# First raw-Bass version of a gated cross-attention block with a routed top-1 expert FFN: hand-pipelined batches on five engines, then expert tiles driven by a token list

A Trainium2 kernel in raw Bass, reviewed for correctness before it was run.

## The reference

~~~python
import numpy as np
import jax
import jax.numpy as jnp
def _softmax(x, axis=-1):
    return jax.nn.softmax(x, axis=axis)
def _gelu(x):
    return jax.nn.gelu(x, approximate=True)
def _silu(x):
    return jax.nn.silu(x)
def _sigmoid(x):
    return jax.nn.sigmoid(x)
def _layernorm(x, axis=-1, eps=1e-05):
    m = jnp.mean(x, axis=axis, keepdims=True)
    v = jnp.var(x, axis=axis, keepdims=True)
    return (x - m) / jnp.sqrt(v + eps)
def _scatter_add(tgt, idx, src, axis=0):
    return tgt.at[idx].add(src)
def _segment_sum(src, seg, n):
    return jax.ops.segment_sum(src, seg, n)
kernel_name = 'mk_flamingo_gated_d1_seqx_r4_30bc59'
def setup_inputs(seed: int=0):
    np.random.seed(seed)
    _w = jnp.asarray
    def _rec_inputs():
        import jax
        import jax.numpy as jnp
        _rk = jax.random.key(seed)
        x = -0.000125 + 0.9999 * jax.random.normal(jax.random.fold_in(_rk, 1), (32, 112, 512), jnp.float32)
        _lenS = 112 - jax.random.randint(jax.random.fold_in(_rk, 7), (32,), 0, max(1, 112 // 4) + 1, jnp.int32)
        _lenS2 = 375 - jax.random.randint(jax.random.fold_in(_rk, 8), (32,), 0, max(1, 375 // 4) + 1, jnp.int32)
        _ctx_2048P = jax.random.normal(jax.random.fold_in(_rk, 11), (32, 16, 512), jnp.float32)
        _ctx_2048c = jax.random.dirichlet(jax.random.fold_in(_rk, 511), 0.3 * jnp.ones((16,), jnp.float32), (32, 375))
        _ctx_2048t = jnp.einsum('bsk,bkd->bsd', _ctx_2048c, _ctx_2048P)
        _ctx_2048t = _ctx_2048t * jax.lax.rsqrt(jnp.mean(jnp.square(_ctx_2048t)) + 1e-12) * 0.953939
        ctx_2048 = -0.000514642 + 1.00011 * (_ctx_2048t + 0.3 * jax.random.normal(jax.random.fold_in(_rk, 611), (32, 375, 512), jnp.float32))
        _validS = jnp.arange(112)[None, :] < _lenS[:, None]
        _validS2 = jnp.arange(375)[None, :] < _lenS2[:, None]
        _causal = jnp.tril(jnp.ones((112, 112), dtype=bool))
        mask_BxS2_bk0 = jnp.logical_not(jnp.broadcast_to(_validS2[:, :], (32, 375)))
        _g = jax.random.normal(jax.random.fold_in(_rk, 9001), (2, 1), jnp.float32)
        _g = jnp.sign(_g) * jnp.maximum(jnp.abs(_g), 1.0) + (_g == 0) * 1.0
        g_xattn = _g[0]
        g_ffn = _g[1]
        return (x, ctx_2048, mask_BxS2_bk0, g_xattn, g_ffn)
    x, ctx_2048, mask_BxS2_bk0, g_xattn, g_ffn = _rec_inputs()
    def _L0_xattn_setup():
        import jax, jax.numpy as jnp
        import numpy as np
        key = jax.random.key(seed)
        k1, k2, k3 = jax.random.split(key, 3)
        B, S, D, M = (8, 512, 512, 128)
        hidden_states = jax.random.normal(k1, (B, S, D), dtype=jnp.float32)
        memory_tokens = jax.random.normal(k2, (B, M, D), dtype=jnp.float32)
        memory_mask = jax.random.randint(k3, (B, M), 0, 2).astype(jnp.bool_)
        return {'hidden_states': hidden_states, 'memory_tokens': memory_tokens, 'memory_mask': memory_mask}
    _L0_xattn_all = _L0_xattn_setup()
    _L0_xattn_in = {k: v for k, v in _L0_xattn_all.items() if k in ()}
    del _L0_xattn_all
    def _L0_ffn_setup():
        import jax, jax.numpy as jnp
        import numpy as np
        B, S, H, E = (4, 512, 512, 8)
        key = jax.random.key(seed)
        k1, k2, k3 = jax.random.split(key, 3)
        x = jax.random.normal(k1, (B, S, H), dtype=jnp.float32)
        Wg = jax.random.normal(k2, (H, E), dtype=jnp.float32) * 0.02
        W = jax.random.normal(k3, (E, H, H), dtype=jnp.float32) * 0.02
        b = jnp.zeros((E, H), dtype=jnp.float32)
        return {'x': x, 'Wg': Wg, 'W': W, 'b': b}
    _L0_ffn_all = _L0_ffn_setup()
    _L0_ffn_in = {k: v for k, v in _L0_ffn_all.items() if k in ('Wg', 'W', 'b')}
    del _L0_ffn_all
    return {'x': x, 'ctx_2048': ctx_2048, 'mask_BxS2_bk0': mask_BxS2_bk0, 'g_xattn': g_xattn, 'g_ffn': g_ffn, 'L0_ffn_Wg': _L0_ffn_in['Wg'], 'L0_ffn_W': _L0_ffn_in['W'], 'L0_ffn_b': _L0_ffn_in['b']}
def reference(x, ctx_2048, mask_BxS2_bk0, g_xattn, g_ffn, L0_ffn_Wg, L0_ffn_W, L0_ffn_b):
    import jax
    import jax.numpy as jnp
    def _L0_xattn_ref(hidden_states, memory_tokens, memory_mask):
        import jax, jax.numpy as jnp
        import numpy as np
        B, S, D = hidden_states.shape
        scale = 1.0 / jnp.sqrt(jnp.asarray(D, hidden_states.dtype))
        scores = jnp.einsum('bsd,bmd->bsm', hidden_states, memory_tokens) * scale
        neg_inf = jnp.asarray(-1e+30, scores.dtype)
        scores = jnp.where(memory_mask[:, None, :], scores, neg_inf)
        attn = jax.nn.softmax(scores, axis=-1)
        readout = jnp.einsum('bsm,bmd->bsd', attn, memory_tokens)
        valid_b = jnp.any(memory_mask, axis=-1)
        out = jnp.where(valid_b[:, None, None], readout, jnp.zeros_like(readout))
        return out
    def _L0_ffn_ref(x, Wg, W, b):
        import jax, jax.numpy as jnp
        import numpy as np
        B, S, H, E = (4, 512, 512, 8)
        logits = jnp.einsum('bsh,he->bse', x, Wg)
        probs = jax.nn.softmax(logits, axis=-1)
        idx = jnp.argmax(probs, axis=-1)
        onehot = jax.nn.one_hot(idx, E, dtype=x.dtype)
        combine = onehot * probs
        y = jnp.einsum('bsh,ehd->bsed', x, W) + b
        out = jnp.einsum('bsed,bse->bsd', y, combine)
        return out
    x = x + jnp.tanh(g_xattn[0]) * _L0_xattn_ref(_layernorm(x, axis=-1), ctx_2048, mask_BxS2_bk0)
    x = x + jnp.tanh(g_ffn[0]) * _L0_ffn_ref(_layernorm(x, axis=-1), L0_ffn_Wg, L0_ffn_W, L0_ffn_b)
    return x
_drawn_inputs = setup_inputs
def setup_inputs(seed=0):
    import zlib
    import numpy as np
    out = dict(_drawn_inputs(seed))
    spreads = {'L0_ffn_b': (0.0, 0.409)}
    factors = {}
    for name, (base, spread) in spreads.items():
        noise = np.random.default_rng([zlib.crc32(name.encode()), seed]).standard_normal(out[name].shape)
        drawn = base * np.exp(spread * noise) if base else spread * noise
        out[name] = jnp.asarray(drawn.astype(out[name].dtype))
    for name, factor in factors.items():
        out[name] = (out[name] * factor).astype(out[name].dtype)
    return out
~~~

## The kernel

A first version; none has passed the check yet.

The kernel normalises each of 32 batches, attends over a masked context with fp32 matmuls, and adds the gated readout to x. A second norm and a gate choose one expert per token, and each token is filed in a DRAM list by expert, with its scale and norm constants. A second phase walks 35 tiles of 128 list rows, gathers the tokens, multiplies by the resident expert weights and scatters the results. Every engine runs the same software pipeline with its own stage offsets, unrolled at both ends with a `Fori` in the middle, and semaphores order all hand-offs.

~~~python
from contextlib import ExitStack
import concourse.bass as bass
from concourse import mybir
F32 = mybir.dt.float32
BF16 = mybir.dt.bfloat16
I32 = mybir.dt.int32
U32 = mybir.dt.uint32
U8 = mybir.dt.uint8
ALU = mybir.AluOpType
ACT = mybir.ActivationFunctionType
AX = mybir.AxisListType
P = 128
EPS = 1e-5
MASKED = -float(2**104)
TURN = 4
class Stage:
    def __init__(self, eng, name, shift):
        self.eng, self.reg = eng, eng.alloc_register(name)
        eng.reg_mov(self.reg, TURN + shift + 1)
    def number(self, j):
        return j.at + 1 if j.turn is None else self.eng.snap(self.reg)
    def begin(self, j):
        if j.turn is not None:
            self.eng.reg_add(self.reg, self.reg, 1)
class Count:
    def __init__(self, at, turn=None):
        self.at, self.turn = at, turn
    def plus(self, n):
        return Count(self.at + n, self.turn)
    def times(self, factor, more=0):
        if self.turn is None:
            return factor * self.at + more
        return self.turn * (factor * TURN) + (factor * self.at + more)
    def rounds(self, slots):
        if self.turn is None:
            return self.at // slots
        return self.turn * (TURN // slots) + self.at // slots
    def slot(self, slots):
        return self.at % slots
    def at_least(self, n):
        least = self.at if self.turn is None else TURN + self.at
        assert self.turn is None or least >= n
        return least >= n
    def within(self, n):
        return self.turn is not None or 0 <= self.at < n
def run(eng, first, last, body):
    loop_from, loop_to = TURN, last // TURN * TURN - (TURN if last % TURN == 0 else 0)
    loop_to = min(loop_to, (last - 4) // TURN * TURN)
    for n in range(first, loop_from):
        body(Count(n))
    with eng.Fori(1, loop_to // TURN) as turn:
        for at in range(TURN):
            body(Count(at, turn))
    for n in range(loop_to, last):
        body(Count(n))
def build(nc, x, ctx, mask, g_attn, g_ffn, w_gate, w_exp, b_exp, out):
    B, S, D = x.shape
    M = ctx.shape[1]
    E = w_gate.shape[1]
    N = B * S
    KC = D // P
    MC = 3
    MP = M // MC
    SCALE = 1.0 / float(D) ** 0.5
    REGION = 4096
    TILES = (N + E * (P - 1)) // P
    NO_TOKEN = N
    LIST = E * REGION + P
    assert M == MC * MP and MP <= P and REGION >= N + P and B % TURN == 0 and S < P
    x_rows = x.rearrange("b s d -> (b s) d")
    mid = nc.dram_tensor("mid_rows", (N + P, D), F32, kind="Internal").ap()
    lst = nc.dram_tensor("token_list", (LIST, 4), I32, kind="Internal").ap()
    with ExitStack() as stack:
        def sb(name, shape, dt=F32):
            return stack.enter_context(nc.sbuf_tensor(name, shape, dt))
        def ps(name):
            return stack.enter_context(nc.psum_tensor(name, [P, 512], F32))
        def sem(name):
            return stack.enter_context(nc.semaphore(name))
        ident = sb("ident", [P, P])
        ones = sb("ones", [P, P])
        ones_bf = sb("ones_bf", [P, P], BF16)
        before = sb("before", [P, P], BF16)
        half = sb("half", [P, 1])
        eps = sb("eps", [P, 1])
        minus = sb("minus", [P, 1])
        token_ids = sb("token_ids", [P, B], I32)
        rev = sb("rev", [P, E])
        upto = sb("upto", [1, E, E])
        tile_no = sb("tile_no", [1, TILES, E])
        tile_row = sb("tile_row", [1, TILES])
        fill = sb("fill", [P, LIST // P * 4], I32)
        fill_rows = fill[:, :].rearrange("p (r c) -> p r c", c=4)
        zero_row = sb("zero_row", [1, D])
        w_sb = sb("w_sb", [P, E * KC * D])
        wg_sb = sb("wg_sb", [P, KC, E])
        b_raw = sb("b_raw", [E * KC, P])
        b_part = [sb(f"b_part{i}", [E * KC, P], BF16) for i in range(3)]
        b_rest = [sb(f"b_rest{i}", [E * KC, P]) for i in range(2)]
        b3 = sb("b3", [3, E * D], BF16)
        mask_u8 = sb("mask_u8", [B, M], U8)
        mask_add = sb("mask_add", [B, M], BF16)
        mask_row = sb("mask_row", [1, B * M], BF16)
        any_valid = sb("any_valid", [B, 1])
        any_diag = sb("any_diag", [B, B])
        gate_in = sb("gate_in", [P, 2])
        gate_th = sb("gate_th", [P, 2])
        gv = sb("gv", [P, B])
        x_sb = sb("x_sb", [S, 4, D])
        ctx_sb = sb("ctx_sb", [MP, 4, MC, D])
        xn = sb("xn", [S, 2, D])
        xnT = sb("xnT", [P, 2, KC, S])
        ctxT = sb("ctxT", [P, 2, KC, M])
        pr = sb("pr", [S, 2, M])
        prT = sb("prT", [MP, 2, MC, S])
        x2 = sb("x2", [S, 2, D])
        xn2 = sb("xn2", [S, 2, D])
        xn2T = sb("xn2T", [P, KC, S])
        lgT = sb("lgT", [E, S])
        st1 = sb("st1", [S, 2, 6])
        mv1 = sb("mv1", [S, 2, 2])
        ve1 = sb("ve1", [S, 2, 2])
        ln1 = sb("ln1", [S, 2, 2])
        st2 = sb("st2", [S, 2, 6])
        mv2 = sb("mv2", [S, 2, 2])
        ve2 = sb("ve2", [S, 2, 2])
        nmax = sb("nmax", [S, 2])
        nbias = sb("nbias", [S, 2])
        psum_row = sb("psum_row", [S, 2])
        rinv = sb("rinv", [S, 2])
        rscale = sb("rscale", [S, 2])
        lmax = sb("lmax", [S, 1])
        lsh = sb("lsh", [S, 2, E])
        lexp = sb("lexp", [S, E])
        lsum = sb("lsum", [S, 2])
        linv = sb("linv", [S, 1])
        key = sb("key", [S, E])
        kmax = sb("kmax", [S, 1])
        hot = sb("hot", [S, 2, E], BF16)
        acc = sb("acc", [P, E], BF16)
        acc_f = sb("acc_f", [P, E])
        posm = sb("posm", [S, E])
        pos_f = sb("pos_f", [S, 1])
        pos = sb("pos", [S, 4], U32)
        pay = sb("pay", [S, 4, 4])
        pay_i = pay[:, :, :].bitcast(I32)
        cnt_i = sb("cnt_i", [1, E], I32)
        til_i = sb("til_i", [1, E], I32)
        til = sb("til", [1, E])
        cum3 = sb("cum3", [1, E, E])
        cum = sb("cum", [1, E])
        past = sb("past", [1, TILES, E])
        past_cum = sb("past_cum", [1, TILES, E])
        t_start = sb("t_start", [1, TILES])
        t_exp = sb("t_exp", [1, TILES])
        t_tmp = sb("t_tmp", [1, TILES])
        t_base = sb("t_base", [1, TILES])
        tile_base = sb("tile_base", [1, TILES], I32)
        tile_expert = sb("tile_expert", [1, TILES], I32)
        li = sb("li", [P, 4, 4], I32)
        li_f = li[:, :, :].bitcast(F32)
        li_u = li[:, :, :].bitcast(U32)
        rows = sb("rows", [P, 4, D])
        rn = sb("rn", [P, 2, D])
        rnT = sb("rnT", [P, 2, D])
        ctx_ps = [ps("ctx_ps0"), ps("ctx_ps1")]
        score_ps = [ps("score_ps0"), ps("score_ps1")]
        read_ps = ps("read_ps")
        prob_ps = ps("prob_ps")
        xT_ps = ps("xT_ps")
        small_ps = ps("small_ps")
        lgT_ps = small_ps[0:E, 0:S]
        lg_ps = small_ps[0:S, P:P + E]
        rank_ps = small_ps[0:S, P + E:P + 2 * E]
        valid_ps = small_ps[:, 256:256 + B]
        count_ps = small_ps[0:1, 300:300 + E]
        row_ps = [xT_ps, prob_ps]
        y_ps = score_ps
        gate_ld, wg_ld, b_ld, mask_ld = sem("gate_ld"), sem("wg_ld"), sem("b_ld"), sem("mask_ld")
        w_ld = sem("w_ld")
        x_ld = [sem(f"x_ld{i}") for i in range(4)]
        ctx_ld = [sem(f"ctx_ld{i}") for i in range(4)]
        fill_st, zero_st, mask_mv, b_mv = sem("fill_st"), sem("zero_st"), sem("mask_mv"), sem("b_mv")
        mid_st = [sem(f"mid_st{i}") for i in range(2)]
        list_st = [sem(f"list_st{i}") for i in range(4)]
        list_ld = [sem(f"list_ld{i}") for i in range(4)]
        row_ld = [sem(f"row_ld{i}") for i in range(4)]
        out_st = [sem(f"out_st{i}") for i in range(4)]
        const = sem("const")
        fill_ok, zero_ok, mask_ok, b_ok = sem("fill_ok"), sem("zero_ok"), sem("mask_ok"), sem("b_ok")
        set_dve, any_ok, valid_mm, th_ok, gv_ok = (sem(n) for n in ("set_dve", "any_ok", "valid_mm", "th_ok", "gv_ok"))
        st1_ok, mv1_ok, ve1_ok, rs1_ok, nm1_ok, xn_ok = (
            sem(n) for n in ("st1_ok", "mv1_ok", "ve1_ok", "rs1_ok", "nm1_ok", "xn_ok"))
        xnT_mm, xnT_ok = sem("xnT_mm"), sem("xnT_ok")
        ctxT_mm = sem("ctxT_mm")
        ctxT_act, ctxT_dve = sem("ctxT_act"), sem("ctxT_dve")
        score_mm, max_ok, nbias_ok, pr_ok = sem("score_mm"), sem("max_ok"), sem("nbias_ok"), sem("pr_ok")
        prT_mm, prT_ok, read_mm = sem("prT_mm"), sem("prT_ok"), sem("read_mm")
        rinv_ok, rscale_ok, x2_ok = sem("rinv_ok"), sem("rscale_ok"), sem("x2_ok")
        st2_ok, mv2_ok, ve2_ok, rs2_ok, nm2_ok, xn2_ok, id_ok = (
            sem(n) for n in ("st2_ok", "mv2_ok", "ve2_ok", "rs2_ok", "nm2_ok", "xn2_ok", "id_ok"))
        xn2T_mm, xn2T_ok, lgT_mm, lgT_ok, lg_mm = (
            sem(n) for n in ("xn2T_mm", "xn2T_ok", "lgT_mm", "lgT_ok", "lg_mm"))
        lmax_ok, lsh_ok, lsum_ok, key_ok, kmax_ok, hot_ok = (
            sem(n) for n in ("lmax_ok", "lsh_ok", "lsum_ok", "key_ok", "kmax_ok", "hot_ok"))
        linv_ok, scale_ok, rank_mm, acc_ok, posm_ok, posf_ok, pos_ok = (
            sem(n) for n in ("linv_ok", "scale_ok", "rank_mm", "acc_ok", "posm_ok", "posf_ok", "pos_ok"))
        count_mm, map_step, map_ok = sem("count_mm"), sem("map_step"), sem("map_ok")
        rn_ok, rnT_mm, rnT_ok, y_mm, y_ok = (sem(n) for n in ("rn_ok", "rnT_mm", "rnT_ok", "y_mm", "y_ok"))
        CONSTS = 14
        block = stack.enter_context(nc.Block())
        @block.sync
        def _(sp):
            def load(j):
                sp.dma_start(x_sb[:, j.slot(4), :], x_rows[bass.ds(j.times(S), S), :]).then_inc(x_ld[j.slot(4)], 16)
                sp.dma_start(ctx_sb[:, j.slot(4), :, :],
                             ctx[bass.ds(j.times(1), 1), :, :].rearrange("o (c p) d -> p (o c) d", c=MC)
                             ).then_inc(ctx_ld[j.slot(4)], 16)
            sp.dma_start(mask_u8[:, :], mask).then_inc(mask_ld, 16)
            load(Count(0))
            sp.dma_start(gate_in[:, 0:1], g_attn.rearrange("(a b) -> a b", a=1).to_broadcast([P, 1])).then_inc(gate_ld, 16)
            sp.dma_start(gate_in[:, 1:2], g_ffn.rearrange("(a b) -> a b", a=1).to_broadcast([P, 1])).then_inc(gate_ld, 16)
            load(Count(1))
            sp.wait_ge(mask_ok, 2)
            sp.dma_start(mask_row[:, :].rearrange("o (b m) -> o b m", b=B), mask_add[:, :]).then_inc(mask_mv, 16)
            sp.dma_start(wg_sb[:, :, :], w_gate.rearrange("(k p) e -> p k e", p=P)).then_inc(wg_ld, 16)
            sp.dma_start(b_raw[:, :], b_exp.rearrange("e (c f) -> (e c) f", f=P)).then_inc(b_ld, 16)
            load(Count(2))
            load(Count(3))
            sp.wait_ge(fill_ok, 2)
            sp.dma_start(lst.rearrange("(p r) c -> p (r c)", p=P), fill[:, :]).then_inc(fill_st, 16)
            sp.wait_ge(zero_ok, 1)
            sp.dma_start(mid[N:N + 1, :], zero_row[:, :]).then_inc(zero_st, 16)
            for i in range(3):
                sp.wait_ge(b_ok, (1, 3, 5)[i])
                sp.dma_start(b3[i:i + 1, :].rearrange("o (a f) -> o a f", f=P), b_part[i][:, :]).then_inc(b_mv, 16)
            def batch(i):
                sp.dma_start(w_sb[:, bass.ds(i.times(D), D)], w_exp[bass.ds(i.times(P), P), :]).then_inc(w_ld, 16)
                sp.wait_ge(x2_ok, i.times(1, 1))
                sp.dma_start(mid[bass.ds(i.times(S), S), :], x2[:, i.slot(2), :]).then_inc(mid_st[i.slot(2)], 16)
                if i.plus(4).within(B):
                    load(i.plus(4))
            run(sp, 0, B, batch)
            for s in range(2):
                sp.wait_ge(mid_st[s], 16 * (B // 2))
            for s in range(4):
                sp.wait_ge(list_st[s], 16 * (B // 4))
            sp.wait_ge(map_ok, 2)
            def tile(t):
                base = sp.value_load(tile_base[0:1, bass.ds(t.times(1), 1)], min_val=0, max_val=LIST - P)
                if t.at_least(4):
                    sp.wait_ge(out_st[t.slot(4)], t.rounds(4) * 16)
                sp.dma_start(li[:, t.slot(4), :], lst[bass.ds(base, P), :]).then_inc(list_ld[t.slot(4)], 16)
            run(sp, 0, TILES, tile)
            for s in range(4):
                sp.wait_ge(out_st[s], 16 * ((TILES - s + 3) // 4))
        @block.gpsimd
        def _(pool):
            pool.memset(ident[:, :], 0.0).then_inc(const, 1)
            pool.memset(ones_bf[:, :], 1.0).then_inc(const, 1)
            pool.memset(ones[:, :], 1.0).then_inc(const, 1)
            pool.memset(half[:, :], -0.5).then_inc(const, 1)
            pool.memset(eps[:, :], EPS).then_inc(const, 1)
            pool.memset(minus[:, :], -1.0).then_inc(const, 1)
            pool.wait_ge(const, 6)
            pool.affine_select(out=ident[:, :], in_=ident[:, :], compare_op=ALU.not_equal, fill=1.0, base=0,
                               pattern=[[-1, P]], channel_multiplier=1).then_inc(const, 1)
            filing = Stage(pool, "filing", -2)
            gathering = Stage(pool, "gathering", 2)
            scattering = Stage(pool, "scattering", 0)
            def spread(j, mv, ve, rstd, shift, mv_ok, ve_ok, rs_ok, nm_ok):
                pool.wait_ge(mv_ok, j.times(1, 1))
                pool.tensor_tensor(ve[:, 0:1], mv[:, 1:2], eps[0:S, :], ALU.add).then_inc(ve_ok, 1)
                pool.tensor_tensor(ve[:, 1:2], mv[:, 0:1], minus[0:S, :], ALU.mult).then_inc(ve_ok, 1)
                pool.wait_ge(ve_ok, j.times(2, 2))
                pool.tensor_tensor(rstd, ve[:, 0:1], half[0:S, :], ALU.pow).then_inc(rs_ok, 1)
                pool.wait_ge(rs_ok, j.times(1, 1))
                pool.tensor_tensor(shift, ve[:, 1:2], rstd, ALU.mult).then_inc(nm_ok, 1)
            def stats1(j):
                a = j.slot(2)
                if j.at_least(2):
                    pool.wait_ge(xn_ok, j.times(1, -1))
                spread(j, mv1[:, a, :], ve1[:, a, :], ln1[:, a, 0:1], ln1[:, a, 1:2], mv1_ok, ve1_ok, rs1_ok, nm1_ok)
            def stats2(j):
                a, b = j.slot(2), j.slot(4)
                if j.at_least(4):
                    pool.wait_ge(list_st[b], j.rounds(4) * 16)
                pool.tensor_copy(pay_i[:, b, 0:1], token_ids[0:S, bass.ds(j.times(1), 1)]).then_inc(id_ok, 1)
                spread(j, mv2[:, a, :], ve2[:, a, :], pay[:, b, 2:3], pay[:, b, 3:4], mv2_ok, ve2_ok, rs2_ok, nm2_ok)
            def file(j):
                now = filing.number(j)
                pool.wait_ge(pos_ok, now)
                pool.wait_ge(scale_ok, now)
                filing.begin(j)
                pool.indirect_dma_start(lst, bass.IndirectOffsetOnAxis(pos[:, j.slot(4):j.slot(4) + 1], 0),
                                        pay_i[:, j.slot(4), :], None).then_inc(list_st[j.slot(4)], 16)
            pool.iota(token_ids[:, :], [[S, B]], base=0, channel_multiplier=1).then_inc(const, 1)
            pool.memset(zero_row[:, :], 0.0).then_inc(zero_ok, 1)
            pool.affine_select(out=before[:, :], in_=ones_bf[:, :], compare_op=ALU.is_gt, fill=0.0, base=0,
                               pattern=[[1, P]], channel_multiplier=-1).then_inc(const, 1)
            pool.iota(rev[:, :], [[-1, E]], base=E, channel_multiplier=0,
                      allow_small_or_imprecise_dtypes=True).then_inc(const, 1)
            pool.iota(acc_f[:, :], [[REGION, E]], base=0, channel_multiplier=0,
                      allow_small_or_imprecise_dtypes=True).then_inc(const, 1)
            pool.wait_ge(const, 11)
            pool.affine_select(out=acc[:, :], in_=acc_f[:, :], compare_op=ALU.is_ge, fill=0.0, base=-(P - 1),
                               pattern=[[0, E]], channel_multiplier=1).then_inc(acc_ok, 1)
            pool.affine_select(out=upto[:, :, :], in_=ones[0:1, 0:E * E].rearrange("o (f e) -> o f e", e=E),
                               compare_op=ALU.is_ge, fill=0.0, base=0,
                               pattern=[[1, E], [-1, E]], channel_multiplier=0).then_inc(const, 1)
            pool.iota(tile_no[:, :, :], [[1, TILES], [0, E]], base=0, channel_multiplier=0,
                      allow_small_or_imprecise_dtypes=True).then_inc(const, 1)
            pool.iota(tile_row[:, :], [[P, TILES]], base=0, channel_multiplier=0,
                      allow_small_or_imprecise_dtypes=True).then_inc(const, 1)
            pool.memset(fill[:, :], 0).then_inc(fill_ok, 1)
            pool.wait_ge(fill_ok, 1)
            pool.memset(fill_rows[:, :, 0:1], NO_TOKEN).then_inc(fill_ok, 1)
            def batch(i):
                if i.plus(3).within(B):
                    stats1(i.plus(3))
                if i.plus(-2).within(B):
                    if i.plus(-2).at == 0 and i.turn is None:
                        pool.wait_ge(fill_st, 16)
                    file(i.plus(-2))
                if i.within(B):
                    stats2(i)
            run(pool, -3, B + 2, batch)
            pool.wait_ge(zero_st, 16)
            for s in range(2):
                pool.wait_ge(mid_st[s], 16 * (B // 2))
            def gather(t):
                b = t.slot(4)
                pool.wait_ge(list_ld[b], t.rounds(4) * 16 + 16)
                gathering.begin(t)
                pool.indirect_dma_start(rows[:, b, :], None, mid,
                                        bass.IndirectOffsetOnAxis(li_u[:, b, 0:1], 0)).then_inc(row_ld[b], 16)
            def scatter(t):
                b = t.slot(4)
                pool.wait_ge(y_ok, scattering.number(t))
                scattering.begin(t)
                pool.indirect_dma_start(out, bass.IndirectOffsetOnAxis(li_u[:, b, 0:1], 0), rows[:, b, :], None,
                                        bounds_check=N - 1, oob_is_err=False).then_inc(out_st[b], 16)
            def tile(i):
                if i.plus(2).within(TILES):
                    gather(i.plus(2))
                if i.within(TILES):
                    scatter(i)
            run(pool, -2, TILES, tile)
        @block.scalar
        def _(act):
            act.wait_ge(gate_ld, 32)
            act.activation(gate_th[:, :], gate_in[:, :], ACT.Tanh).then_inc(th_ok, 1)
            def ctx_part(j, k):
                act.wait_ge(ctxT_mm, j.times(4, k + 1))
                if k == 0 and j.at_least(2):
                    act.wait_ge(score_mm, j.times(1, -1))
                act.activation(ctxT[:, j.slot(2), k, :], ctx_ps[k % 2][:, 0:M], ACT.Copy).then_inc(ctxT_act, 1)
            def batch(i):
                j = i.plus(-1)
                if j.within(B):
                    act.wait_ge(xn2T_mm, j.times(1, 1))
                    if j.at_least(1):
                        act.wait_ge(lgT_mm, j.times(1))
                    act.activation(xn2T[:, :, :].rearrange("p k s -> p (k s)"), xT_ps[:, 0:KC * S], ACT.Copy
                                   ).then_inc(xn2T_ok, 1)
                j = i.plus(-2)
                if j.within(B):
                    act.wait_ge(lsh_ok, j.times(1, 1))
                    act.activation(lexp[:, :], lsh[:, j.slot(2), :], ACT.Exp,
                                   accum_out=lsum[:, j.slot(2):j.slot(2) + 1]).then_inc(lsum_ok, 1)
                j = i.plus(2)
                if j.within(B):
                    ctx_part(j, 0)
                    ctx_part(j, 2)
                j = i.plus(-1)
                if j.within(B):
                    act.wait_ge(lgT_mm, j.times(1, 1))
                    if j.at_least(1):
                        act.wait_ge(lg_mm, j.times(1))
                    act.activation(lgT[:, :], lgT_ps, ACT.Copy).then_inc(lgT_ok, 1)
                j = i.plus(2)
                if j.within(B):
                    act.wait_ge(xnT_mm, j.times(1, 1))
                    act.activation(xnT[:, j.slot(2), :, :].rearrange("p k s -> p (k s)"), xT_ps[:, 0:KC * S],
                                   ACT.Copy).then_inc(xnT_ok, 1)
                j = i.plus(1)
                if j.within(B):
                    a = j.slot(2)
                    act.wait_ge(nbias_ok, j.times(1, 1))
                    if j.at_least(2):
                        act.wait_ge(prT_mm, j.times(1, -1))
                        act.wait_ge(rinv_ok, j.times(1, -1))
                    act.activation(pr[:, a, :], score_ps[a][0:S, 0:M], ACT.Exp, bias=nbias[:, a:a + 1], scale=SCALE,
                                   accum_out=psum_row[:, a:a + 1]).then_inc(pr_ok, 1)
            run(act, -2, B + 2, batch)
            def tile(t):
                act.wait_ge(row_ld[t.slot(4)], t.rounds(4) * 16 + 16)
                act.wait_ge(list_ld[t.slot(4)], t.rounds(4) * 16 + 16)
                if t.at_least(2):
                    act.wait_ge(rnT_mm, t.times(1, -1))
                act.activation(rn[:, t.slot(2), :], rows[:, t.slot(4), :], ACT.Identity,
                               bias=li_f[:, t.slot(4), 3:4], scale=li_f[:, t.slot(4), 2:3]).then_inc(rn_ok, 1)
            run(act, 0, TILES, tile)
        @block.vector
        def _(dve):
            dve.wait_ge(mask_ld, 16)
            dve.tensor_scalar(mask_add[:, :], mask_u8[:, :], -1.0, -MASKED, ALU.add, ALU.mult).then_inc(mask_ok, 1)
            dve.tensor_reduce(any_valid[:, :], mask_u8[:, :], AX.X, ALU.max).then_inc(mask_ok, 1)
            aggregating1 = Stage(dve, "aggregating1", 3)
            aggregating2 = Stage(dve, "aggregating2", 0)
            def stats1(j):
                a = j.slot(2)
                dve.wait_ge(x_ld[j.slot(4)], j.rounds(4) * 16 + 16)
                dve.bn_stats(st1[:, a, :], x_sb[:, j.slot(4), :]).then_inc(st1_ok, 1)
                if j.at_least(2):
                    dve.wait_ge(nm1_ok, j.times(1, -1))
                dve.wait_ge(st1_ok, aggregating1.number(j))
                aggregating1.begin(j)
                dve.bn_aggr(mv1[:, a, :], st1[:, a, :]).then_inc(mv1_ok, 1)
            def apply1(j):
                a = j.slot(2)
                dve.wait_ge(nm1_ok, j.times(1, 1))
                if j.at_least(2):
                    dve.wait_ge(xnT_mm, j.times(1, -1))
                dve.tensor_scalar(xn[:, a, :], x_sb[:, j.slot(4), :], ln1[:, a, 0:1], ln1[:, a, 1:2],
                                  ALU.mult, ALU.add).then_inc(xn_ok, 1)
            def apply2(j):
                a, b = j.slot(2), j.slot(4)
                dve.wait_ge(nm2_ok, j.times(1, 1))
                if j.at_least(2):
                    dve.wait_ge(xn2T_mm, j.times(1, -1))
                dve.tensor_scalar(xn2[:, a, :], x2[:, a, :], pay[:, b, 2:3], pay[:, b, 3:4],
                                  ALU.mult, ALU.add).then_inc(xn2_ok, 1)
            def ctx_part(j, k):
                dve.wait_ge(ctxT_mm, j.times(4, k + 1))
                if k == 1 and j.at_least(2):
                    dve.wait_ge(score_mm, j.times(1, -1))
                dve.tensor_copy(ctxT[:, j.slot(2), k, :], ctx_ps[k % 2][:, 0:M]).then_inc(ctxT_dve, 1)
            def set_up():
                dve.wait_ge(mask_ok, 2)
                dve.wait_ge(const, 11)
                dve.tensor_scalar(any_diag[:, :], ident[0:B, 0:B], any_valid[:, :], None, ALU.mult).then_inc(any_ok, 1)
                dve.wait_ge(b_ld, 16)
                dve.tensor_copy(b_part[0][:, :], b_raw[:, :]).then_inc(b_ok, 1)
                dve.wait_ge(b_ok, 1)
                dve.tensor_tensor(b_rest[0][:, :], b_raw[:, :], b_part[0][:, :], ALU.subtract).then_inc(b_ok, 1)
                dve.wait_ge(b_ok, 2)
                dve.tensor_copy(b_part[1][:, :], b_rest[0][:, :]).then_inc(b_ok, 1)
                dve.wait_ge(b_ok, 3)
                dve.tensor_tensor(b_rest[1][:, :], b_rest[0][:, :], b_part[1][:, :], ALU.subtract).then_inc(b_ok, 1)
                dve.wait_ge(b_ok, 4)
                dve.tensor_copy(b_part[2][:, :], b_rest[1][:, :]).then_inc(b_ok, 1)
                dve.wait_ge(valid_mm, 1)
                dve.wait_ge(th_ok, 1)
                dve.tensor_scalar(gv[:, :], valid_ps, gate_th[:, 0:1], None, ALU.mult).then_inc(gv_ok, 1)
                dve.wait_ge(gv_ok, 1)
                dve.wait_ge(acc_ok, 1)
            def batch(i):
                j = i.plus(-1)
                if j.within(B):
                    apply2(j)
                j = i
                if j.within(B):
                    dve.wait_ge(prT_mm, j.times(1, 1))
                    if j.at_least(2):
                        dve.wait_ge(read_mm, j.times(1, -1))
                    dve.tensor_copy(prT[:, j.slot(2), :, :].rearrange("p c s -> p (c s)"), prob_ps[0:MP, 0:MC * S]
                                    ).then_inc(prT_ok, 1)
                j = i.plus(2)
                if j.within(B):
                    ctx_part(j, 1)
                j = i.plus(1)
                if j.within(B):
                    a = j.slot(2)
                    dve.wait_ge(score_mm, j.times(1, 1))
                    dve.tensor_reduce(nmax[:, a:a + 1], score_ps[a][0:S, 0:M], AX.X, ALU.max, negate=True
                                      ).then_inc(max_ok, 1)
                j = i.plus(2)
                if j.within(B):
                    ctx_part(j, 3)
                j = i.plus(1)
                if j.within(B):
                    a = j.slot(2)
                    dve.wait_ge(max_ok, j.times(1, 1))
                    if j.at_least(2):
                        dve.wait_ge(pr_ok, j.times(1, -1))
                    dve.tensor_scalar(nbias[:, a:a + 1], nmax[:, a:a + 1], SCALE, None, ALU.mult).then_inc(nbias_ok, 1)
                if i.turn is None and i.at == -1:
                    set_up()
                j = i.plus(-2)
                if j.within(B):
                    a, b = j.slot(2), j.slot(4)
                    dve.wait_ge(rank_mm, j.times(1, 1))
                    dve.tensor_tensor(posm[:, :], rank_ps, hot[:, a, :], ALU.mult).then_inc(posm_ok, 1)
                    dve.tensor_tensor(acc[0:S, :], acc[0:S, :], hot[:, a, :], ALU.add).then_inc(acc_ok, 1)
                    dve.wait_ge(posm_ok, j.times(1, 1))
                    dve.tensor_reduce(pos_f[:, :], posm[:, :], AX.X, ALU.add).then_inc(posf_ok, 1)
                    dve.wait_ge(lsum_ok, j.times(1, 1))
                    dve.reciprocal(linv[:, :], lsum[:, a:a + 1]).then_inc(linv_ok, 1)
                    dve.wait_ge(posf_ok, j.times(1, 1))
                    dve.wait_ge(id_ok, j.times(1, 1))
                    dve.tensor_copy(pos[:, b:b + 1], pos_f[:, :]).then_inc(pos_ok, 1)
                    dve.wait_ge(linv_ok, j.times(1, 1))
                    dve.tensor_scalar(pay[:, b, 1:2], linv[:, :], gate_th[0:S, 1:2], None, ALU.mult
                                      ).then_inc(scale_ok, 1)
                j = i.plus(2)
                if j.within(B):
                    apply1(j)
                j = i.plus(3)
                if j.within(B):
                    stats1(j)
                j = i
                if j.within(B):
                    a = j.slot(2)
                    dve.wait_ge(pr_ok, j.times(1, 1))
                    dve.reciprocal(rinv[:, a:a + 1], psum_row[:, a:a + 1]).then_inc(rinv_ok, 1)
                    dve.wait_ge(rinv_ok, j.times(1, 1))
                    dve.tensor_tensor(rscale[:, a:a + 1], rinv[:, a:a + 1], gv[0:S, bass.ds(j.times(1), 1)], ALU.mult
                                      ).then_inc(rscale_ok, 1)
                    dve.wait_ge(rscale_ok, j.times(1, 1))
                    if j.at_least(2):
                        dve.wait_ge(mid_st[a], j.rounds(2) * 16)
                    dve.wait_ge(read_mm, j.times(1, 1))
                    dve.scalar_tensor_tensor(x2[:, a, :], read_ps[0:S, :], rscale[:, a:a + 1], x_sb[:, j.slot(4), :],
                                             ALU.mult, ALU.add).then_inc(x2_ok, 1)
                    dve.wait_ge(x2_ok, j.times(1, 1))
                    dve.bn_stats(st2[:, a, :], x2[:, a, :]).then_inc(st2_ok, 1)
                    if j.at_least(2):
                        dve.wait_ge(nm2_ok, j.times(1, -1))
                    dve.wait_ge(st2_ok, aggregating2.number(j))
                    aggregating2.begin(j)
                    dve.bn_aggr(mv2[:, a, :], st2[:, a, :]).then_inc(mv2_ok, 1)
                j = i.plus(-1)
                if j.within(B):
                    a = j.slot(2)
                    dve.wait_ge(lg_mm, j.times(1, 1))
                    dve.tensor_reduce(lmax[:, :], lg_ps, AX.X, ALU.max).then_inc(lmax_ok, 1)
                    dve.wait_ge(lmax_ok, j.times(1, 1))
                    if j.at_least(2):
                        dve.wait_ge(lsum_ok, j.times(1, -1))
                    dve.tensor_scalar(lsh[:, a, :], lg_ps, lmax[:, :], None, ALU.subtract).then_inc(lsh_ok, 1)
                    dve.wait_ge(lsh_ok, j.times(1, 1))
                    dve.scalar_tensor_tensor(key[:, :], lsh[:, a, :], 0.0, rev[0:S, :], ALU.is_ge, ALU.mult
                                             ).then_inc(key_ok, 1)
                    dve.wait_ge(key_ok, j.times(1, 1))
                    dve.tensor_reduce(kmax[:, :], key[:, :], AX.X, ALU.max).then_inc(kmax_ok, 1)
                    dve.wait_ge(kmax_ok, j.times(1, 1))
                    dve.tensor_scalar(hot[:, a, :], key[:, :], kmax[:, :], None, ALU.is_equal).then_inc(hot_ok, 1)
            run(dve, -3, B + 2, batch)
            steps = [0]
            def step(ins):
                steps[0] += 1
                ins.then_inc(map_step, 1)
                dve.wait_ge(map_step, steps[0])
            dve.wait_ge(count_mm, 1)
            step(dve.tensor_scalar(cnt_i[:, :], count_ps, float(P - 1), None, ALU.add))
            step(dve.tensor_scalar(til_i[:, :], cnt_i[:, :], 7, None, ALU.arith_shift_right))
            step(dve.tensor_copy(til[:, :], til_i[:, :]))
            step(dve.tensor_tensor(cum3[:, :, :], upto[:, :, :], til[:, :].rearrange("o (f e) -> o f e", f=1).to_broadcast([1, E, E]), ALU.mult))
            step(dve.tensor_reduce(cum[:, :], cum3[:, :, :], AX.X, ALU.add))
            cum_all = cum[:, :].rearrange("o (f e) -> o f e", f=1).to_broadcast([1, TILES, E])
            step(dve.tensor_tensor(past[:, :, :], tile_no[:, :, :], cum_all, ALU.is_ge))
            step(dve.tensor_tensor(past_cum[:, :, :], past[:, :, :], cum_all, ALU.mult))
            step(dve.tensor_reduce(t_exp[:, :], past[:, :, :], AX.X, ALU.add))
            step(dve.tensor_reduce(t_start[:, :], past_cum[:, :, :], AX.X, ALU.max))
            step(dve.scalar_tensor_tensor(t_tmp[:, :], t_start[:, :], -float(P), tile_row[:, :], ALU.mult, ALU.add))
            step(dve.scalar_tensor_tensor(t_base[:, :], t_exp[:, :], float(REGION), t_tmp[:, :], ALU.mult, ALU.add))
            dve.tensor_scalar(tile_base[:, :], t_base[:, :], float(E * REGION), None, ALU.min).then_inc(map_ok, 1)
            dve.tensor_scalar(tile_expert[:, :], t_exp[:, :], float(E - 1), None, ALU.min).then_inc(map_ok, 1)
            def tile(i):
                t = i.plus(1)
                if t.within(TILES):
                    dve.wait_ge(rnT_mm, t.times(1, 1))
                    if t.at_least(2):
                        dve.wait_ge(y_mm, t.times(1, -1))
                    dve.tensor_copy(rnT[:, t.slot(2), :], row_ps[t.slot(2)][:, :]).then_inc(rnT_ok, 1)
                t = i
                if t.within(TILES):
                    b = t.slot(4)
                    dve.wait_ge(y_mm, t.times(1, 1))
                    dve.scalar_tensor_tensor(rows[:, b, :], y_ps[t.slot(2)][:, :], li_f[:, b, 1:2], rows[:, b, :],
                                             ALU.mult, ALU.add).then_inc(y_ok, 1)
            run(dve, -1, TILES, tile)
        @block.tensor
        def _(pe):
            turning_logits = Stage(pe, "turning_logits", -1)
            def ctx_turn(j, k):
                if k == 0:
                    pe.wait_ge(ctx_ld[j.slot(4)], j.rounds(4) * 16 + 16)
                if k >= 2 or j.at_least(1):
                    pe.wait_ge((ctxT_act, ctxT_dve)[k % 2], j.times(2, k // 2))
                for c in range(MC):
                    last = pe.transpose(ctx_ps[k % 2][:, c * MP:(c + 1) * MP],
                                        ctx_sb[:, j.slot(4), c, k * P:(k + 1) * P], ident[0:MP, 0:MP])
                last.then_inc(ctxT_mm, 1)
            def x_turn(j):
                pe.wait_ge(xn_ok, j.times(1, 1))
                if j.turn is not None or j.at - 2 >= 1:
                    pe.wait_ge(xn2T_ok, j.times(1, -2))
                for k in range(KC):
                    last = pe.transpose(xT_ps[:, k * S:(k + 1) * S], xn[:, j.slot(2), k * P:(k + 1) * P],
                                        ident[0:S, 0:S])
                last.then_inc(xnT_mm, 1)
            def x2_turn(j):
                pe.wait_ge(xn2_ok, j.times(1, 1))
                pe.wait_ge(xnT_ok, j.times(1, 3) if j.turn is not None else min(j.at + 3, B))
                for k in range(KC):
                    last = pe.transpose(xT_ps[:, k * S:(k + 1) * S], xn2[:, j.slot(2), k * P:(k + 1) * P],
                                        ident[0:S, 0:S])
                last.then_inc(xn2T_mm, 1)
            def scores(j):
                a = j.slot(2)
                pe.wait_ge(xnT_ok, j.times(1, 1))
                pe.wait_ge(ctxT_act, j.times(2, 2))
                pe.wait_ge(ctxT_dve, j.times(2, 2))
                if j.at_least(2):
                    pe.wait_ge(pr_ok, j.times(1, -1))
                for k in range(KC):
                    pe.matmul(score_ps[a][0:S, 0:M], xnT[:, a, k, :], ctxT[:, a, k, :], start=(k == 0), stop=False)
                pe.matmul(score_ps[a][0:S, 0:M], ones_bf[0:1, 0:S], mask_row[0:1, bass.ds(j.times(M), M)],
                          start=False, stop=True).then_inc(score_mm, 1)
            def ranks(j):
                a = j.slot(2)
                pe.wait_ge(hot_ok, j.times(1, 1))
                pe.wait_ge(acc_ok, j.times(1, 1))
                pe.matmul(rank_ps, ones_bf[:, 0:S], acc[:, :], start=True, stop=False)
                pe.matmul(rank_ps, before[0:S, 0:S], hot[:, a, :], start=False, stop=True).then_inc(rank_mm, 1)
            def batch(i):
                j = i.plus(1)
                if j.within(B):
                    scores(j)
                j = i.plus(-2)
                if j.within(B):
                    ranks(j)
                j = i
                if j.within(B):
                    a = j.slot(2)
                    pe.wait_ge(pr_ok, j.times(1, 1))
                    if j.at_least(1):
                        pe.wait_ge(prT_ok, j.times(1))
                    for c in range(MC):
                        last = pe.transpose(prob_ps[0:MP, c * S:(c + 1) * S], pr[:, a, c * MP:(c + 1) * MP],
                                            ident[0:S, 0:S])
                    last.then_inc(prT_mm, 1)
                j = i.plus(-1)
                if j.within(B):
                    x2_turn(j)
                j = i.plus(2)
                if j.within(B):
                    for k in range(KC):
                        ctx_turn(j, k)
                j = i.plus(-1)
                if j.within(B):
                    pe.wait_ge(xn2T_ok, j.times(1, 1))
                    if j.at_least(1):
                        pe.wait_ge(posm_ok, j.times(1))
                    for k in range(KC):
                        last = pe.matmul(lgT_ps, wg_sb[:, k, :], xn2T[:, k, :], start=(k == 0), stop=(k == KC - 1))
                    last.then_inc(lgT_mm, 1)
                j = i.plus(2)
                if j.within(B):
                    x_turn(j)
                j = i
                if j.within(B):
                    a = j.slot(2)
                    pe.wait_ge(prT_ok, j.times(1, 1))
                    if j.at_least(1):
                        pe.wait_ge(x2_ok, j.times(1))
                    for c in range(MC):
                        last = pe.matmul(read_ps[0:S, :], prT[:, a, c, :], ctx_sb[:, j.slot(4), c, :],
                                         start=(c == 0), stop=(c == MC - 1))
                    last.then_inc(read_mm, 1)
                j = i.plus(-1)
                if j.within(B):
                    pe.wait_ge(lgT_ok, turning_logits.number(j))
                    turning_logits.begin(j)
                    pe.transpose(lg_ps, lgT[:, :], ident[0:E, 0:E]).then_inc(lg_mm, 1)
            pe.wait_ge(const, 7)
            for n in range(-2, 0):
                batch(Count(n))
                if n == -2:
                    pe.wait_ge(mask_mv, 16)
            pe.wait_ge(any_ok, 1)
            pe.matmul(valid_ps, ones[0:B, :], any_diag[:, :], start=True, stop=True).then_inc(valid_mm, 1)
            pe.wait_ge(const, CONSTS - 3)
            pe.wait_ge(wg_ld, 16)
            pe.wait_ge(gv_ok, 1)
            run(pe, 0, B + 2, batch)
            pe.wait_ge(acc_ok, B + 1)
            pe.wait_ge(posm_ok, B)
            pe.matmul(count_ps, ones_bf[0:S, 0:1], acc[0:S, :], start=True, stop=True).then_inc(count_mm, 1)
            pe.wait_ge(w_ld, 16 * B)
            pe.wait_ge(b_mv, 48)
            pe.wait_ge(map_ok, 2)
            def tile(i):
                t = i.plus(1)
                if t.within(TILES):
                    a = t.slot(2)
                    pe.wait_ge(rn_ok, t.times(1, 1))
                    if t.at_least(2):
                        pe.wait_ge(rnT_ok, t.times(1, -1))
                    for k in range(KC):
                        last = pe.transpose(row_ps[a][:, k * P:(k + 1) * P], rn[:, a, k * P:(k + 1) * P], ident[:, :])
                    last.then_inc(rnT_mm, 1)
                t = i
                if t.within(TILES):
                    a = t.slot(2)
                    expert = pe.value_load(tile_expert[0:1, bass.ds(t.times(1), 1)], min_val=0, max_val=E - 1)
                    pe.wait_ge(rnT_ok, t.times(1, 1))
                    if t.at_least(2):
                        pe.wait_ge(y_ok, t.times(1, -1))
                    for k in range(KC):
                        pe.matmul(y_ps[a][:, :], rnT[:, a, k * P:(k + 1) * P],
                                  w_sb[:, bass.ds(expert * (KC * D) + k * D, D)], start=(k == 0), stop=False)
                    pe.matmul(y_ps[a][:, :], ones_bf[0:3, :], b3[:, bass.ds(expert * D, D)],
                              start=False, stop=True).then_inc(y_mm, 1)
            run(pe, -1, TILES, tile)
_INS = ["x", "ctx_2048", "mask_BxS2_bk0", "g_xattn", "g_ffn", "L0_ffn_Wg", "L0_ffn_W", "L0_ffn_b"]
def kernel(**inputs):
    import numpy as _np
    import concourse.bacc as _bacc
    from concourse import mybir as _mybir
    from concourse.bass_utils import run_bass_kernel_spmd as _run
    nc = _bacc.Bacc("TRN2", target_bir_lowering=False, num_devices=1)
    arrays, args = {}, []
    for name in _INS:
        a = _np.ascontiguousarray(inputs[name])
        if a.dtype == _np.bool_:
            a = a.view(_np.uint8)
        if name == "L0_ffn_W":
            a = a.reshape(-1, a.shape[-1])
        arrays[f"in_{name}"] = a
        args.append(nc.dram_tensor(f"in_{name}", a.shape, _mybir.dt.from_np(a.dtype), kind="ExternalInput").ap())
    b, s, d = inputs["x"].shape
    out = nc.dram_tensor("out_rows", (b * s, d), _mybir.dt.float32, kind="ExternalOutput").ap()
    build(nc, *args, out)
    r = _run(nc, [arrays], core_ids=[0])
    return r.results[0]["out_rows"].reshape(b, s, d)
~~~

## The check

The check is the build for the chip, then a run in the instruction-level simulator with its race detector on. The run must end, and the outputs must be finite and agree with the reference within bounds. The ways it can end:

A. it passes
B. a data race: two accesses to the same memory (SBUF, PSUM or DRAM) that nothing orders, a PSUM bank conflict among them
C. a semaphore race: a wait that different increments can meet, or an increment or clear that is not ordered with a wait and can change what the wait sees
D. deadlock or hang: instructions wait on each other for ever, whether the build finds the cycle, the simulator stops, or the run times out
E. NaN or inf turns up in an output or on the way
F. wrong values: finite, but they differ from the reference by more than the check allows
G. a read of memory that was never written or still holds another tile's data, or an access out of bounds
H. the build refuses the kernel: no space, an operand or instruction that the hardware rules do not allow, or a check of the builder such as low-precision accumulation
I. the chip stops the program with an error

## The review, before the run

**Space.** SBUF comes to about 199 kB per partition (`w_sb` 64 KiB, `ctx_sb` 24 KiB, `mask_row` 24,000 B). The Trainium skill's SBUF page gives about 208 KiB usable, so it fits. PSUM is eight tensors of one bank each. There are about 100 semaphores.

**Loop helper.** `run` over (-3, 34) loops i = 4..27 and unrolls the rest. The largest stage index in the loop is 27+3 = 30, below 32. SP reaches 27+4 = 31. Tiles reach 29, below 35. `Stage` starts at `TURN + shift + 1`, which equals j+1 on the first looped trip for shifts -2, -1, 0 and 3. These are safe.

**`small_ps` bank (PE, ACT, DVE).**
- Each step is gated in turn: lgT(j) waits `posm_ok` ≥ j, the ACT copy waits `lgT_mm`, and lg(j) waits `lgT_ok`.
- DVE then waits `lg_mm`, ranks(j) waits `hot_ok`, and posm waits `rank_mm`.
- Accumulation groups in this bank never interleave, so `start=True` harms none of them.

**`xT_ps`.** x_turn(j) waits `xn2T_ok` ≥ j-2 and x2_turn(j) waits `xnT_ok` ≥ j+3. Both match the issue order. `ctx_ps` alternates with exact counts (2j + k//2).

**Buffer reuse.** `x_sb` and `ctx_sb` are reloaded after `x2_ok`, which follows `read_mm`. `pay` waits `list_st`, and `x2` waits `mid_st`. These are safe.

**Routing.** `acc` row 127 holds e·4096, exact in bf16, and counts stay at or below 32. TILES = 35 covers the worst case. Spare tiles clamp to row 32768, which is filled with token N. Row N of `mid` is zero, and the scatter drops it through `bounds_check`.

**Prologue, traced trip by trip.** This is the place that deserves the least trust, because `set_up` sits inside a DVE trip while its PE partner sits between PE trips.

DVE trips run as follows:
- i = -3: stats1(0).
- i = -2: ctx_part(0,1), ctx_part(0,3), apply1(0), stats1(1). `xn_ok` = 1.
- i = -1: ctx_part(1,1), the score max of batch 0, ctx_part(1,3), `nbias`, then `set_up()`, and only after it apply1(1).

`set_up` contains `dve.wait_ge(valid_mm, 1)`. Until that passes, `xn_ok` stays at 1, because `apply1` is its only source.

PE trips run as follows:
- n = -2: ctx_turn(0), then x_turn(0), which needs `xn_ok` ≥ 1. This passes.
- n = -1: scores(0), ctx_turn(1, 0..3), then x_turn(1) with `pe.wait_ge(xn_ok, j.times(1, 1))`, that is `xn_ok` ≥ 2.
- Only after both trips come `pe.wait_ge(any_ok, 1)` and the matmul with `.then_inc(valid_mm, 1)`.

The earlier work of these trips completes. ACT copies parts (1,0) and (1,2), and DVE copies (1,1) and (1,3) before `set_up`. PE therefore reaches x_turn(1) and waits for apply1(1), while DVE waits in `set_up` for a matmul that PE has queued behind x_turn(1). Each engine's program is in order and nothing else increments either semaphore.

The other engines then stall too. ACT waits for `xnT_mm` ≥ 2, Pool for `mv1_ok` ≥ 3, and SP for `x2_ok` ≥ 1. The cycle depends on no timing or data.

The fix is to issue the valid matmul before x_turn(1) on PE, or to move the `valid_mm` half of `set_up` after apply1(1) on DVE.

**Before the stall.** The mask, norm and score steps reached by then are all gated (`mask_ok`, `mask_mv`, `st1_ok`, `nm1_ok`, `max_ok`), and no race is visible there. What could pre-empt the hang is a build refusal. Candidates are the DMAs between `[1, 32, 375]` and `[32, 375]` views, Pool `pow`, and register pressure from the many looped wait expressions. No line shown proves any of these illegal.

Chances: A 1%, B 4%, C 2%, D 81%, E 1%, F 1%, G 2%, H 7%, I 1%.

Forecast: D

## The result

The version deadlocked.

~~~text
DeadlockException: Deadlock detected!
simulate(): machine quiescent with 24 timeline(s) still parked — deadlock:
  core 0 I-1056: parked on SemWait { wait: SyncWait { sync_type: semaphore, id: 151, ant_name: Some("xnT_mm"), wait_mode: sem_ge_imm, wait_value: Some(2), wait_reg: None }, receive_overhead_ns: 8 }
  core 0 I-1058: parked on DeviceAcquire { device: Engine { engine: Activation, component: WAIT_STAGE }, role: OTHER, parts: DeviceParts { mask: 65535, mode: 0 } }
  core 0 I-1060: parked on DeviceAcquire { device: Engine { engine: Activation, component: WAIT_STAGE }, role: OTHER, parts: DeviceParts { mask: 65535, mode: 0 } }
  core 0 I-1426: parked on SemWait { wait: SyncWait { sync_type: semaphore, id: 142, ant_name: Some("valid_mm"), wait_mode: sem_ge_imm, wait_value: Some(1), wait_reg: None }, receive_overhead_ns: 11 }
  core 0 I-2375: parked on DeviceAcquire { device: Engine { engine: PE, component: WAIT_STAGE }, role: OTHER, parts: DeviceParts { mask: 65535, mode: 0 } }
  core 0 I-2375: parked on SemWait { wait: SyncWait { sync_type: semaphore, id: 150, ant_name: Some("xn_ok"), wait_mode: sem_ge_imm, wait_value: Some(2), wait_reg: None }, receive_overhead_ns: 29 }
  core 0 I-2376: parked on DeviceAcquire { device: Engine { engine: PE, component: WAIT_STAGE }, role: OTHER, parts: DeviceParts { mask: 65535, mode: 0 } }
  core 0 I-2377: parked on DeviceAcquire { device: Engine { engine: PE, component: WAIT_STAGE }, role: OTHER, parts: DeviceParts { mask: 65535, mode: 0 } }
  core 0 I-2378: parked on DeviceAcquire { device: Engine { engine: PE, component: WAIT_STAGE }, role: OTHER, parts: DeviceParts { mask: 65535, mode: 0 } }
  core 0 I-2380: parked on DeviceAcquire { device: Engine { engine: PE, component: WAIT_STAGE }, role: OTHER, parts: DeviceParts { mask: 65535, mode: 0 } }
  core 0 I-2384: parked on DeviceAcquire { device: Engine { engine: PE, component: WAIT_STAGE }, role: OTHER, parts: DeviceParts { mask: 65535, mode: 0 } }
  core 0 I-573: parked on SemWait { wait: SyncWait { sync_type: semaphore, id: 146, ant_name: Some("mv1_ok"), wait_mode: sem_ge_imm, wait_value: Some(3), wait_reg: None }, receive_overhead_ns: 35 }
  core 0 I-574: parked on DeviceAcquire { device: Engine { engine: Pool, component: WAIT_STAGE }, role: OTHER, parts: DeviceParts { mask: 65535, mode: 0 } }
  core 0 I-576: parked on DeviceAcquire { device: Engine { engine: Pool, component: WAIT_STAGE }, role: OTHER, parts: DeviceParts { mask: 65535, mode: 0 } }
[cut]
~~~

## The repair

A later version passed the same check. Against the failing version:

~~~diff
--- before.py
+++ after.py
@@ -330,7 +330,8 @@
                 pool.wait_ge(mid_st[s], 16 * (B // 2))
             def gather(t):
                 b = t.slot(4)
-                pool.wait_ge(list_ld[b], t.rounds(4) * 16 + 16)
+                pool.wait_ge(list_ld[b], gathering.number(t) * 4 + (12 - 4 * b) if t.turn is not None
+                             else t.rounds(4) * 16 + 16)
                 gathering.begin(t)
                 pool.indirect_dma_start(rows[:, b, :], None, mid,
                                         bass.IndirectOffsetOnAxis(li_u[:, b, 0:1], 0)).then_inc(row_ld[b], 16)
@@ -412,9 +413,10 @@
                 a = j.slot(2)
                 dve.wait_ge(x_ld[j.slot(4)], j.rounds(4) * 16 + 16)
                 dve.bn_stats(st1[:, a, :], x_sb[:, j.slot(4), :]).then_inc(st1_ok, 1)
+                now = aggregating1.number(j)
                 if j.at_least(2):
                     dve.wait_ge(nm1_ok, j.times(1, -1))
-                dve.wait_ge(st1_ok, aggregating1.number(j))
+                dve.wait_ge(st1_ok, now)
                 aggregating1.begin(j)
                 dve.bn_aggr(mv1[:, a, :], st1[:, a, :]).then_inc(mv1_ok, 1)
             def apply1(j):
@@ -485,8 +487,6 @@
                     if j.at_least(2):
                         dve.wait_ge(pr_ok, j.times(1, -1))
                     dve.tensor_scalar(nbias[:, a:a + 1], nmax[:, a:a + 1], SCALE, None, ALU.mult).then_inc(nbias_ok, 1)
-                if i.turn is None and i.at == -1:
-                    set_up()
                 j = i.plus(-2)
                 if j.within(B):
                     a, b = j.slot(2), j.slot(4)
@@ -525,9 +525,10 @@
                                              ALU.mult, ALU.add).then_inc(x2_ok, 1)
                     dve.wait_ge(x2_ok, j.times(1, 1))
                     dve.bn_stats(st2[:, a, :], x2[:, a, :]).then_inc(st2_ok, 1)
+                    now = aggregating2.number(j)
                     if j.at_least(2):
                         dve.wait_ge(nm2_ok, j.times(1, -1))
-                    dve.wait_ge(st2_ok, aggregating2.number(j))
+                    dve.wait_ge(st2_ok, now)
                     aggregating2.begin(j)
                     dve.bn_aggr(mv2[:, a, :], st2[:, a, :]).then_inc(mv2_ok, 1)
                 j = i.plus(-1)
@@ -546,6 +547,8 @@
                     dve.tensor_reduce(kmax[:, :], key[:, :], AX.X, ALU.max).then_inc(kmax_ok, 1)
                     dve.wait_ge(kmax_ok, j.times(1, 1))
                     dve.tensor_scalar(hot[:, a, :], key[:, :], kmax[:, :], None, ALU.is_equal).then_inc(hot_ok, 1)
+                if i.turn is None and i.at == -1:
+                    set_up()
             run(dve, -3, B + 2, batch)
             steps = [0]
             def step(ins):
~~~

## Which parts matter

Each of these was run through the same check:

- the repair without its part at lines 333 to 333 (from `pool.wait_ge(list_ld[b], t.rounds(4) * 16 + 16)`) of the failing version: passed the check
- the repair without its part at lines 415 to 417 (from `if j.at_least(2):`) of the failing version: passed the check
- the repair without its part at lines 528 to 530 (from `if j.at_least(2):`) of the failing version: passed the check
- only the part of the repair at lines 333 to 333 (from `pool.wait_ge(list_ld[b], t.rounds(4) * 16 + 16)`) of the failing version: deadlocked, as before
- only the part of the repair at lines 415 to 417 (from `if j.at_least(2):`) of the failing version: deadlocked, as before
- only the part of the repair at lines 488 to 489 (from `if i.turn is None and i.at == -1:`) of the failing version: deadlocked, as before

## Why

The fault is the position of two waits in the prologue, one on VectorE and one on TensorE. Each engine takes its waits, and the increments behind them, in program order.

On VectorE, trip i = -1 ends its `nbias` step and then reaches `if i.turn is None and i.at == -1:` and `set_up()`. Inside, `dve.wait_ge(valid_mm, 1)` stands before the return to the trip. Later in the same trip come `apply1(j)` with j = 1, the only source of the second `xn_ok` increment, and `stats1(j)` with j = 2.

On TensorE, the loop `for n in range(-2, 0):` runs both prologue trips first. In trip n = -1 the call `x_turn(j)` has j = 1, so `pe.wait_ge(xn_ok, j.times(1, 1))` asks for 2. Only after the loop come `pe.wait_ge(any_ok, 1)` and the matmul with `.then_inc(valid_mm, 1)`, the only increment of that semaphore.

So VectorE waits at `valid_mm` for a matmul that TensorE has behind x_turn(1), and TensorE waits in x_turn(1) for an apply1(1) that VectorE has behind `set_up`.

The message matches:
- `valid_mm` at 1 is the VectorE wait, the only wait on that semaphore.
- `xn_ok` at 2 belongs to I-2375, which is also listed on the PE WAIT_STAGE. On PE that value means x_turn(1).
- `xnT_mm` at 2 is ScalarE's prologue wait for j = 1, since x_turn(1) never finished.
- `mv1_ok` at 3 is Pool's `spread` for j = 2, whose `bn_aggr` stands behind `set_up` on VectorE.

The list is cut, so SP's place is not printed.

The repair removes the call after `nbias` and puts it at the end of the trip. apply1(1) and stats1(2) now run first. `xn_ok` reaches 2, TensorE finishes x_turn(1) and leaves the loop, and `any_ok` from `set_up` releases the valid matmul. `gv_ok` then lets TensorE enter batch 0. The cycle is removed, not hidden; no wait was dropped. The steps of trip -1 that `set_up` now follows use nothing it writes: `gv` is first read at i = 0.

The other three parts have nothing to do with the deadlock:
- Leaving out the `list_ld` part, the `aggregating1` part or the `aggregating2` part, one at a time, still passed.
- The `list_ld` part alone and the `aggregating1` part alone still deadlocked.
- The `list_ld` part keeps the same value: with t = 4r + b, `gathering.number(t) * 4 + (12 - 4 * b)` is 16r + 16, as before.
- The `aggregating` parts only take the number earlier. In unrolled trips it is `j.at + 1` either way, so the stalled trips are unchanged.

The run with only the deletion at lines 488 to 489 also deadlocked. There `set_up` is never called, so by the code `any_ok` and `gv_ok` never rise and TensorE cannot pass `pe.wait_ge(any_ok, 1)`. Its message is not printed, so that place is a reading of the code. Deletion and new call are two halves of one move.

Not run: the move with all three other parts left out together, the new call alone, and the `aggregating2` part alone. What the three parts were worth, if anything, is not settled.

## On a chip

A chip would hang as well: both waits are in the program and neither increment can ever be issued. This rests on the code and on the Trainium skill's page "Debugging Trainium Hangs", which lists an unsatisfiable set of semaphore waits as a cause of kernel hangs; no chip run is shown.

## The review in hindsight

The review was right in letter and cause. The deciding step was to write out the prologue trips of both engines side by side and ask where the only increment of each awaited semaphore stands: `apply1` for `xn_ok`, the valid matmul for `valid_mm`. That put each increment behind a wait on its own engine which needs the other increment.

Its predicted secondary stalls, ScalarE at `xnT_mm` 2 and Pool at `mv1_ok` 3, appear in the message. Its SP stall at `x2_ok` falls in the cut part or is not listed.

Its second proposed fix, moving the `valid_mm` half of `set_up` after apply1(1), is close to the repair, which moves the whole call to the end of the trip. The first, an earlier valid matmul on TensorE, was not run, nor was the second as worded.

The build refusals it kept open, namely the mask DMA between views, Pool `pow` and register pressure, did not come first. The later version keeps that DMA and `pow` and passes.

## What to carry to other kernels

When one-time set-up work is placed inside a pipelined prologue, list for each of its waits the increments it needs, and everything that stands before each of them in the program of the engine that issues it. If that list contains a wait met only by work behind the set-up on the first engine, the kernel hangs whatever the timing. Do this with real trip numbers for the unrolled trips, where the stage offsets put different batches in one trip. When moving such a block, check that nothing it now follows uses its results.
